# A change to a kernel

A Trainium2 kernel in raw Bass. Each change is traced through the code before it is run; then its result is given, and at the end why.

## The inputs

From the reference program:

~~~python
kernel_name = 'mk_seq_postln_d1_jaxref_r8_15ba76'
_drawn_inputs = setup_inputs
def setup_inputs(seed: int=0):
    np.random.seed(seed)
    _w = jnp.asarray
    def _L0_attn_setup():
        import jax, jax.numpy as jnp
        import numpy as np
        D_MODEL = 256
        N_HEADS = 16
        SEQ_LEN = 256
        BATCH = 2
        BIAS_MAX = 8.0
        def alibi_bias(n_heads, seq_len, dtype):
            pos = jnp.arange(1 - seq_len, 1, dtype=dtype)
            m = jnp.arange(1, n_heads + 1, dtype=dtype) * (BIAS_MAX / n_heads)
            slopes = 1.0 / 2.0 ** m
            return pos[None, :] * slopes[:, None]
        key = jax.random.key(seed)
        k1, k2, k3 = jax.random.split(key, 3)
        s = 1.0 / np.sqrt(D_MODEL)
        x = jax.random.normal(k1, (BATCH, SEQ_LEN, D_MODEL), dtype=jnp.float32)
        Wqkv = jax.random.normal(k2, (3 * D_MODEL, D_MODEL), dtype=jnp.float32) * s
        b_qkv = jnp.zeros((3 * D_MODEL,), dtype=jnp.float32)
        Wout = jax.random.normal(k3, (D_MODEL, D_MODEL), dtype=jnp.float32) * s
        b_out = jnp.zeros((D_MODEL,), dtype=jnp.float32)
        return {'x': x, 'Wqkv': Wqkv, 'b_qkv': b_qkv, 'Wout': Wout, 'b_out': b_out}
    _L0_attn_in = _L0_attn_setup()
    def _L0_ffn_setup():
        import jax, jax.numpy as jnp
        import numpy as np
        TOP_K = 8
        key = jax.random.key(seed)
        k0, k1, k2, k3, k4 = jax.random.split(key, 5)
        B, S, H = (1, 128, 256)
        E, I = (64, 96)
        return {'hidden_states': jax.random.normal(k0, (B, S, H), dtype=jnp.float32), 'gate_w': jax.random.normal(k1, (E, H), dtype=jnp.float32) * 0.02, 'w1': jax.random.normal(k2, (E, H, I), dtype=jnp.float32) * 0.02, 'w3': jax.random.normal(k3, (E, H, I), dtype=jnp.float32) * 0.02, 'w2': jax.random.normal(k4, (E, I, H), dtype=jnp.float32) * 0.02}
    _L0_ffn_in = _L0_ffn_setup()
    _d = {'L0_attn_x': _L0_attn_in['x'], 'L0_attn_Wqkv': _L0_attn_in['Wqkv'], 'L0_attn_b_qkv': _L0_attn_in['b_qkv'], 'L0_attn_Wout': _L0_attn_in['Wout'], 'L0_attn_b_out': _L0_attn_in['b_out'], 'L0_ffn_gate_w': _L0_ffn_in['gate_w'], 'L0_ffn_w1': _L0_ffn_in['w1'], 'L0_ffn_w3': _L0_ffn_in['w3'], 'L0_ffn_w2': _L0_ffn_in['w2']}
    _x0 = _d['L0_attn_x']
    _d['L0_attn_x'] = jax.random.normal(jax.random.fold_in(jax.random.key(seed), 1), (2, 512, 256), dtype=_x0.dtype)
    del _x0
    return _d
def setup_inputs(seed=0):
    import zlib
    import numpy as np
    out = dict(_drawn_inputs(seed))
    spreads = {'L0_attn_b_qkv': (0.0, 0.1), 'L0_attn_b_out': (0.0, 0.1)}
    factors = {'L0_ffn_gate_w': 8.0, 'L0_ffn_w1': 8.0, 'L0_ffn_w3': 8.0, 'L0_ffn_w2': 8.0}
    for name, (base, spread) in spreads.items():
        noise = np.random.default_rng([zlib.crc32(name.encode()), seed]).standard_normal(out[name].shape)
        drawn = base * np.exp(spread * noise) if base else spread * noise
        out[name] = jnp.asarray(drawn.astype(out[name].dtype))
    for name, factor in factors.items():
        out[name] = (out[name] * factor).astype(out[name].dtype)
    return out
~~~

## The kernel

This version passes the check below. Parts that the changes do not touch are left out, as marked.

~~~python
from contextlib import ExitStack
import numpy as np
import concourse.bass as bass
from concourse import mybir
F32 = mybir.dt.float32
BF16 = mybir.dt.bfloat16
F16 = mybir.dt.float16
I32 = mybir.dt.int32
U32 = mybir.dt.uint32
ALU = mybir.AluOpType
ACT = mybir.ActivationFunctionType
AX = mybir.AxisListType
P = 128
NEG = -1.0e30
# ... lines 15 to 20 stand in the diff
    slopes = (np.float32(1.0) / np.float32(2.0) ** m).astype(np.float32)
    bias = slopes[:, None] * pos[None, :]
# ... lines 23 to 28 left out
def layer(nc, x, w_qkv, b_qkv, w_out, b_out, gate_w, w1, w3, w2, out):
    B, S, D = x.shape
    H, HD = 16, D // 16
    E, _, I = w1.shape
    TOPK = 8
    T = B * S // P
    TB = S // P
    KC = D // P
    G = 4
    UNITS = B * H // G
    NT = E + (B * S * TOPK - E) // P + 1
    ROUNDS = NT + GR
    EPS = 1e-5
    x_tiles = x.rearrange("b (t p) d -> p (b t) d", p=P)
    out_tiles = out.rearrange("b (t p) d -> (b t) p d", p=P)
    with ExitStack() as ctx:
        def sem(name):
            return ctx.enter_context(nc.semaphore(name))
        def dram(name, shape, dt):
            return nc.dram_tensor(name, shape, dt, kind="Internal").ap()
# ... lines 49 to 51 left out
        x1_d = dram("x1_d", (B * S, D), F32)
        y_d = dram("y_d", (NT * P, D), F32)
        def sb(name, shape, dt, c=ctx):
            return c.enter_context(nc.sbuf_tensor(name, shape, dt))
        w13 = sb("w13", [P, E, 2, KC, I], F32)
        X = sb("X", [P, T, D], F32)
        ident = sb("ident", [P, P], F32)
        identb = sb("identb", [P, P], BF16)
        stats = sb("stats", [P, T, 6], F32)
# ... lines 61 to 66 stand in the diff
        VH = HD + 1
        V = sb("V", [P, T, H * VH + 16], F32, att)
        WoT = sb("WoT", [P, 4, D], F32, att)
# ... lines 70 to 75 stand in the diff
        xT = sb("xT", [P, KC, B * S], F32, pro)
        qk_f = sb("qk_f", [P, 2, S], F32, pro)
        qk_r = sb("qk_r", [P, 2, S], F32, pro)
# ... lines 79 to 85 stand in the diff
        pro.close()
        PT = sb("PT", [P, PRING, 2, S], F32, att)
# ... lines 88 to 127 stand in the diff
        silu = sb("silu", [P, 2, I], F32)
        act_a = sb("act_a", [P, 2, I], F32)
        aT = sb("aT", [I, 2, P], F32)
        yo = sb("yo", [P, 4, D], F32)
        ps = ctx.enter_context(nc.psum_tensor("ps", [P, 8, 512], F32))
        x_in = [sem(f"x_in{b}") for b in range(B)]
        wqkv_in = sem("wqkv_in"); bias_in = sem("bias_in"); wo_in = sem("wo_in"); rows_in = sem("rows_in")
        consts = sem("consts"); pads = sem("pads")
        pe_job = sem("pe_job"); act_job = sem("act_job"); dve_job = sem("dve_job")
        part1 = sem("part1"); rest1 = sem("rest1"); part2 = sem("part2"); part3 = sem("part3")
        pieces_out = [sem(f"pieces_out{i}") for i in range(2)]
        stack_in = [sem(f"stack_in{i}") for i in range(4)]
# ... lines 140 to 151 stand in the diff
        a_ready = sem("a_ready"); aT_ps = sem("aT_ps"); aT_ready = sem("aT_ready"); y_ps = sem("y_ps")
        yo_ready = sem("yo_ready"); y_out = [sem(f"y_out{i}") for i in range(4)]
        row_in = [sem(f"row_in{i}") for i in range(8)]
        wk_ready = sem("wk_ready"); rows_used = sem("rows_used"); fin_ready = sem("fin_ready"); out_done = sem("out_done")
        dve_step = sem("dve_step"); pool_step = sem("pool_step")
        jobs = [("wT", 0), ("wT", 1), ("wT", 2)]
# ... lines 158 to 161 left out
        qk_jobs = [j for j in jobs if j[0] == "qk"]
        def evacuated(eng, i):
# ... lines 164 to 203 stand in the diff
        def _(sp):
            sp.dma_start(w_raw[:, :, :], w_qkv.rearrange("(r p) d -> p r d", p=P)).then_inc(wqkv_in, 16)
# ... lines 206 to 223 left out
            def read_stack(u):
                b, g = divmod(u, 4)
                for r in (4 * b + 2 * (g // 2), 4 * b + 2 * (g // 2) + 1):
                    sp.wait_ge(pieces_out[r % 2], 48 * (r // 2 + 1))
                if u >= 4:
                    sp.wait_ge(b_done, (u - 3) * 8)
                h0 = G * (g % 2)
                for dst, m in ((Qs, g // 2), (Ks, 2 + g // 2)):
                    sp.dma_start(dst[0:96, g, :, :],
                                 stack_d[b, m, h0 * HD:(h0 + G) * HD, :, :].rearrange("(h d) j t -> (d j) h t", d=HD)
                                 ).then_inc(stack_in[g], 16)
            def load_w13(n):
                e = slice(4 * n, 4 * n + 4)
                for j, w in enumerate((w1, w3)):
                    sp.dma_start(w13[:, e, j, :, :].rearrange("p e c i -> p e (c i)"),
                                 w[e].rearrange("e (p c) i -> p e (c i)", c=KC)).then_inc(w13_in, 16)
            for r in range(len(qk_jobs)):
                write_pieces(r)
# ... lines 242 to 256 stand in the diff
                    sp.dma_start(y_d[t * P:(t + 1) * P, :], yo[:, t % 4, :]).then_inc(y_out[t % 4], 16)
            for t in range(T):
# ... lines 259 to 262 left out
        def _(pool):
            n = 0
            def step(ins):
                nonlocal n
                n += 1
                ins.then_inc(pool_step, 1)
                pool.wait_ge(pool_step, n)
# ... lines 270 to 287 left out
            for r in range(len(qk_jobs)):
                pool.wait_ge(part2, r + 1)
                if r >= 2:
# ... lines 291 to 325 stand in the diff
                if i >= NG:
                    pool.wait_ge(t_ps, i + 1 - NG)
# ... lines 328 to 339 left out
        def _(act):
# ... lines 341 to 353 left out
            for i, j in enumerate(jobs):
                if j[0] in on_act:
                    job(i)
                elif j[0] == "qk":
# ... lines 358 to 362 left out
                    act.copy(qk_p[:, r % 2, 1, :], qk_r[:, r % 2, :]).then_inc(part2, 1)
                    r += 1
# ... lines 365 to 372 stand in the diff
                if n >= PRING:
# ... lines 374 to 376 left out
            def heads_out(u):
                act.wait_ge(pv_done, 8 * (u + 1))
# ... lines 379 to 405 stand in the diff
            act.copy(te_row[:, 0:NT], ps[0:1, 6, 0:NT]).then_inc(te_out, 1)
            act.wait_ge(oh_used, T * TOPK)
            act.copy(ids[:, 0:NT], ps[:, 7, 0:NT]).then_inc(ids_ready, 1)
            def round_(i):
# ... lines 410 to 413 left out
                if i >= 4:
# ... lines 415 to 418 left out
                    act.copy(yo[:, t % 4, :], ps[:, 6 + t % 2, 0:D]).then_inc(yo_ready, 1)
# ... lines 420 to 428 stand in the diff
            n_step = 0
            def step(ins):
                nonlocal n_step
                n_step += 1
                ins.then_inc(dve_step, 1)
                dve.wait_ge(dve_step, n_step)
# ... lines 435 to 442 left out
            for i, j in enumerate(jobs):
# ... lines 444 to 460 left out
                elif j[0] == "v":
                    for t in (2 * j[1], 2 * j[1] + 1):
                        if t == 0:
                            dve.wait_ge(consts, 5)
                        ins = dve.tensor_tensor(V[:, t, 0:H * VH].rearrange("p (h d) -> p h d", d=VH)[:, :, 0:HD],
# ... lines 466 to 482 stand in the diff
                step(dve.tensor_scalar(m3[:, :, 0, :], m, -1.0, None, ALU.mult))
                step(dve.scalar_tensor_tensor(out=rr, in0=m, scalar=-1.0, in1=m3[:, :, 0, :], op0=ALU.mult, op1=ALU.subtract))
                step(dve.tensor_copy(m3[:, :, 1, :], rr))
                dve.tensor_tensor(m3[:, :, 2, :], rr, m3[:, :, 1, :], ALU.subtract).then_inc(mx3_ready, 1)
            def normalise(u):
                b, g = divmod(u, 4)
                dve.wait_ge(rows_ps, u + 1)
                dve.tensor_tensor(ctxT[:, b, g, :], OT[:, :], ps[:, 7, :], ALU.mult).then_inc(ctx_ready, 1)
# ... lines 491 to 501 stand in the diff
            for q in pieces_out:
# ... lines 503 to 552 stand in the diff
            step(dve.tensor_tensor_scan(cnt[:, 1, :], onesf[:, :], cnt[:, 0, :], 0.0, ALU.mult, ALU.add))
            step(dve.tensor_tensor(cnt[:, 2, :], cnt[:, 1, :], cnt[:, 0, :], ALU.subtract))
            step(dve.tensor_scalar(cnt[:, 3, :], cnt[:, 2, :], float(P), 1.0, ALU.mult, ALU.add))
# ... lines 556 to 562 stand in the diff
                ins = dve.max(sl8[:, t, :], Sl[:, t, :])
            step(ins)
            step(dve.tensor_scalar(slot_i[:, :, :], sl8[:, :, :], -1.0, None, ALU.add))
# ... lines 566 to 579 stand in the diff
            step(dve.tensor_reduce(zs[:, 1, :], Wc[:, :, :], AX.X, ALU.add))
# ... lines 581 to 583 left out
            for t in range(T):
                ins = dve.tensor_scalar(Wc[:, t, :], Wc[:, t, :], zs[:, 3, t:t + 1], None, ALU.mult)
            step(ins)
            def round_(i):
# ... lines 588 to 595 left out
                if i >= 1:
                    t = i - 1
# ... lines 598 to 612 stand in the diff
                    n = t * TOPK + k
# ... lines 614 to 616 left out
                    dve.scalar_tensor_tensor(out=X[:, t, :], in0=rows[:, n % 8, :], scalar=wk[:, t, k:k + 1], in1=X[:, t, :],
                                             op0=ALU.mult, op1=ALU.add).then_inc(rows_used, 1)
                dve.wait_ge(rows_used, (t + 1) * TOPK)
                step(dve.bn_stats(stats[:, t, :], X[:, t, :]))
                step(dve.bn_aggr(mv[:, t, :], stats[:, t, :]))
                dve.tensor_scalar(rstd[:, t:t + 1], mv[:, t, 1:2], EPS, None, ALU.add).then_inc(ln_var, 1)
                dve.wait_ge(ln_sd, t + 2)
                step(dve.reciprocal(rstd[:, t:t + 1], rstd[:, t:t + 1]))
                dve.tensor_scalar(X[:, t, :], X[:, t, :], mv[:, t, 0:1], rstd[:, t:t + 1],
                                  ALU.subtract, ALU.mult).then_inc(fin_ready, 1)
        @block.tensor
        def _(pe):
            pe.wait_ge(consts, 1)
            pe.wait_ge(wqkv_in, 16)
            for i, j in enumerate(jobs):
                kind, bank = j[0], ps[:, i % 8, :]
# ... lines 633 to 661 left out
                else:
                    for c in range(KC):
                        last = pe.transpose(bank[:, c * E:(c + 1) * E], gate_raw[:, c * P:(c + 1) * P], ident[0:E, 0:E])
                last.then_inc(pe_job, 1)
            for i in range(len(jobs) - 8, len(jobs)):
# ... lines 667 to 700 stand in the diff
                    pe.wait_ge(ot_ready, u)
                for hp in range(2):
                    n = u * 8 + 2 * kb + hp
                    pe.wait_ge(exp_done, n + 1)
                    for j in range(2):
                        h = 2 * hp + j
                        last = pe.matmul(ps[32 * h:32 * h + 32, 6, kb * P:S],
                                         V[:, b * TB + kb, (G * g + h) * VH:(G * g + h) * VH + 32],
                                         PT[:, n % PRING, j, 0:S - kb * P], start=(kb == 0), stop=(kb == TB - 1))
                    last.then_inc(pv_done, 1)
            def max_rows(u):
                pe.wait_ge(mx3_ready, u + 1)
                misc_free(pe, "T", u)
                for i in range(TB):
                    last = pe.matmul(ps[0:3 * G, 7, i * P:(i + 1) * P],
                                     mx3[:, u % 2, i, :, :].rearrange("p j h -> p (j h)"), identb[:, :], start=True, stop=True)
                last.then_inc(mT_ps, 1)
            def sums(u):
                pe.wait_ge(ot_ready, u + 1)
                misc_free(pe, "S", u)
                for i in range(TB):
# ... lines 722 to 794 stand in the diff
            e = {}
# ... lines 796 to 829 left out
def kernel(**inputs):
# ... lines 831 to 836 left out
    for name in _INS:
        a = _np.ascontiguousarray(inputs[name])
        arrays[f"in_{name}_dram"] = a
        args.append(nc.dram_tensor(f"in_{name}_dram", a.shape, _mybir.dt.from_np(a.dtype), kind="ExternalInput").ap())
# ... lines 841 to 847 left out
~~~

## The check

Each version is built for the chip and then run in the instruction-level simulator with its race detector on. The run must end, and the outputs must be finite and agree with the reference within bounds. A version can fail by a data race, a semaphore race, a deadlock, NaN or inf, wrong values, a read of memory that it has not written, or a refusal by the build. The simulator fills memory that was never written with NaN and refuses most reads of bytes that still belong to an earlier tile.

## Change 1, to the kernel above

~~~diff
--- before.py
+++ after.py
@@ -15,6 +15,7 @@
 SLOTS = 3
 GR = 4
 PRING = 4
+OR = 8
 def alibi_rows(heads, seq):
     pos = np.arange(1 - seq, 1, dtype=np.float32)
     m = np.arange(1, heads + 1, dtype=np.float32) * np.float32(8.0 / heads)
@@ -61,6 +62,18 @@
         mv = sb("mv", [P, T, 2], F32)
         rstd = sb("rstd", [P, T], F32)
         gateT = sb("gateT", [P, KC, E], F32)
+        x1T = sb("x1T", [P, 2, KC, P], F32)
+        L = sb("L", [P, T, E], F32)
+        Sl = sb("Sl", [P, T, E], F32)
+        top8 = sb("top8", [P, T, 8], F32)
+        upper = sb("upper", [P, P], BF16)
+        onesb = sb("onesb", [P, P], BF16)
+        onesf = sb("onesf", [P, E], F32)
+        iota_h = sb("iota_h", [P, P], F16)
+        tok_i = sb("tok_i", [P, T], I32)
+        tok = sb("tok", [P, T], F32)
+        te_row = sb("te_row", [1, ROUNDS], I32)
+        ids = sb("ids", [P, ROUNDS], U32)
         att = ExitStack()
         Qs = sb("Qs", [102, 4, G, S], BF16, att)
         Ks = sb("Ks", [102, 4, G, S], BF16, att)
@@ -70,6 +83,7 @@
         maskA = sb("maskA", [P, P], BF16, att)
         maskB = sb("maskB", [P, P], BF16, att)
         sumsel = sb("sumsel", [P, G], F32, att)
+        bo = sb("bo", [P, D], F32, att)
         pro = ExitStack()
         w_raw = sb("w_raw", [P, 6, D], F32, pro)
         WT = sb("WT", [P, KC, 3 * D], F32, pro)
@@ -79,7 +93,6 @@
         qk_p = sb("qk_p", [P, 2, 3, S], BF16, pro)
         bqk = sb("bqk", [P, 4], F32, pro)
         bv = sb("bv", [P, D], F32, pro)
-        bo = sb("bo", [P, D], F32, pro)
         wo_raw = sb("wo_raw", [P, KC, D], F32, pro)
         wo_pad = sb("wo_pad", [P, KC, H * 32], F32, pro)
         gate_raw = sb("gate_raw", [E, D], F32, pro)
@@ -88,40 +101,27 @@
         ctxT = sb("ctxT", [P, B, 4, S], F32, att)
         OT = sb("OT", [P, S], F32, att)
         rsum = sb("rsum", [P, TB, G], F32, att)
-        rsum32 = sb("rsum32", [P, TB, G, 32], F32, att)
         mx = sb("mx", [P, 2, TB, G], F32, att)
         mr = sb("mr", [P, 2, TB, G], F32, att)
         mx3 = sb("mx3", [P, 2, TB, 3, G], BF16, att)
         mT = sb("mT", [3 * G, 2, S], BF16, att)
         att.close()
         w2s = sb("w2s", [I, E, D], F32)
-        x1T = sb("x1T", [P, 2, KC, P], F32)
-        L = sb("L", [P, T, E], F32)
         Wc = sb("Wc", [P, T, E], F32)
-        Sl = sb("Sl", [P, T, E], F32)
         Mk = sb("Mk", [P, T, E], BF16)
-        top8 = sb("top8", [P, T, 8], F32)
         sl8 = sb("sl8", [P, T, 8], F32)
         slot_u = sb("slot_u", [P, T, 8], U32)
         slot_i = sb("slot_i", [P, T, 8], I32)
         part_i = sb("part_i", [P, 2, T, 8], I32)
         part_f = sb("part_f", [P, 2, T, 8], F32)
-        upper = sb("upper", [P, P], BF16)
-        onesb = sb("onesb", [P, P], BF16)
-        onesf = sb("onesf", [P, E], F32)
-        iota_f = sb("iota_f", [P, P], F32)
-        iota_h = sb("iota_h", [P, P], F16)
-        tok = sb("tok", [P, T], F32)
         cnt = sb("cnt", [P, 4, E], F32)
         cnt_i = sb("cnt_i", [P, 2, E], I32)
         te = sb("te", [P, E + 1], F32)
-        te_row = sb("te_row", [1, ROUNDS], I32)
-        ids = sb("ids", [P, ROUNDS], U32)
         zs = sb("zs", [P, 4, T], F32)
         wk = sb("wk", [P, T, 8], F32)
-        junk = sb("junk", [P, E], F32)
-        ohA = sb("ohA", [P, 4, P], F16)
-        ohB = sb("ohB", [P, 4, P], F16)
+        junk = sb("junk", [P, 4, E], F32)
+        ohA = sb("ohA", [P, OR, P], F16)
+        ohB = sb("ohB", [P, OR, P], F16)
         NG = 4
         gx = sb("gx", [P, NG, D], F32)
         gxT = sb("gxT", [P, 2, KC, P], F32)
@@ -140,12 +140,12 @@
         a_done = sem("a_done"); max_done = sem("max_done"); mx3_ready = sem("mx3_ready"); mT_ps = sem("mT_ps")
         mT_ready = sem("mT_ready"); mrow_in = [sem(f"mrow_in{i}") for i in range(4)]
         b_done = sem("b_done"); exp_done = sem("exp_done"); pv_done = sem("pv_done"); ot_ready = sem("ot_ready")
-        sums_ps = sem("sums_ps"); rsum_ready = sem("rsum_ready"); rsum32_ready = sem("rsum32_ready"); rows_ps = sem("rows_ps"); ctx_ready = sem("ctx_ready"); proj_ps = sem("proj_ps"); y_ready = sem("y_ready")
+        sums_ps = sem("sums_ps"); rsum_ready = sem("rsum_ready"); rows_ps = sem("rows_ps"); ctx_ready = sem("ctx_ready"); proj_ps = sem("proj_ps"); y_ready = sem("y_ready")
         ln_sd = sem("ln_sd"); ln_var = sem("ln_var"); x1_ready = sem("x1_ready"); x1_out = sem("x1_out")
         w13_in = sem("w13_in"); w2_in = sem("w2_in")
         r_xT_ps = sem("r_xT_ps"); r_xT = sem("r_xT"); r_log_ps = sem("r_log_ps"); r_log = sem("r_log")
         mask_ready = sem("mask_ready"); pos_ps = sem("pos_ps"); shifted = sem("shifted"); exps = sem("exps")
-        oh_ready = sem("oh_ready"); oh_used = sem("oh_used"); te_ready = sem("te_ready"); te_ps = sem("te_ps")
+        xb_ready = sem("xb_ready"); parts_ready = sem("parts_ready"); ohA_ready = sem("ohA_ready"); ohB_ready = sem("ohB_ready"); oh_used = sem("oh_used"); te_ready = sem("te_ready"); te_ps = sem("te_ps")
         te_out = sem("te_out"); ids_ready = sem("ids_ready")
         gx_in = [sem(f"gx_in{i}") for i in range(NG)]
         t_ps = sem("t_ps"); gxT_ready = sem("gxT_ready"); gu_ps = sem("gu_ps"); silu_ready = sem("silu_ready")
@@ -164,40 +164,39 @@
             mine = jobs[i][0] in on_act
             n = sum((j[0] in on_act) == mine for j in jobs[:i + 1])
             eng.wait_ge(act_job if mine else dve_job, n)
-        uses = []
-        for u in range(2):
-            uses += [("A", u * 8 + n) for n in range(8)]
+        uses = [("A", n) for n in range(16)]
         for u in range(UNITS):
-            for i in range(TB):
+            for n in range(8):
                 if u + 2 < UNITS:
-                    uses += [("A", (u + 2) * 8 + 2 * i + hp) for hp in range(2)]
-                uses += [("B", u * 8 + 2 * i + hp) for hp in range(2)]
-        slot_of = {use: n % SLOTS for n, use in enumerate(uses)}
+                    uses.append(("A", (u + 2) * 8 + n))
+                uses.append(("B", u * 8 + n))
+        both = len(uses) - 16
+        slot_of = {use: n % SLOTS if n < both else n % 2 for n, use in enumerate(uses)}
+        def slot_read(eng, use):
+            kind, i = use
+            eng.wait_ge(max_done if kind == "A" else exp_done, i + 1)
         def slot_free(eng, use):
-            n = uses.index(use)
-            if n >= SLOTS:
-                kind, i = uses[n - SLOTS]
-                eng.wait_ge(max_done if kind == "A" else exp_done, i + 1)
+            before = [v for v in uses[:uses.index(use)] if slot_of[v] == slot_of[use]]
+            if before:
+                slot_read(eng, before[-1])
         def slot(use):
             return ps[:, 2 * slot_of[use]:2 * slot_of[use] + 2, :]
+        misc = [("T", 0)]
+        for u in range(UNITS):
+            misc += [("T", u + 1)] if u + 1 < UNITS else []
+            misc += [("S", u - 1), ("L", u - 1)] if u else []
+        misc += [("S", UNITS - 1), ("L", UNITS - 1)]
         def misc_free(eng, kind, i):
             n = misc.index((kind, i))
             if n:
                 k, j = misc[n - 1]
-                eng.wait_ge({"T": mT_ready, "S": rsum_ready, "L": ctx_ready, "O": y_ready}[k], j + 1)
-        misc = [("T", 0)]
-        for u in range(UNITS):
-            for i in range(TB):
-                if i == 0 and u + 1 < UNITS:
-                    misc.append(("T", u + 1))
-                if i == 2 and u >= 1:
-                    misc.append(("S", u - 1))
-                if i == 3 and u >= 1:
-                    misc.append(("L", u - 1))
-                if u == 5:
-                    misc.append(("O", i))
-        misc += [("S", UNITS - 1), ("L", UNITS - 1)]
-        misc += [("O", TB + i) for i in range(TB)]
+                eng.wait_ge({"T": mT_ready, "S": rsum_ready, "L": ctx_ready}[k], j + 1)
+        def router_T(t):
+            return ps[:, 4, t % 2 * KC * P:(t % 2 + 1) * KC * P]
+        def router_L(t):
+            return ps[:, 5, t % 2 * E:(t % 2 + 1) * E]
+        def proj_bank(t):
+            return ps[:, 4 + t % 2 if t < TB else t % TB, 0:D]
         block = ctx.enter_context(nc.Block())
         rows = w13[:, 0:8, :, :, :].rearrange("p e j c i -> p e (j c i)")[:, :, 0:D]
         @block.sync
@@ -242,15 +241,19 @@
                 if r % 2 == 0 and 2 <= r <= 4:
                     read_stack(r - 2)
                     read_stack(r - 1)
-            for u in range(4, UNITS):
-                for n in range(4):
-                    load_w13(4 * (u - 4) + n)
-                read_stack(u)
-            sp.wait_ge(y_ready, T)
+            n = 0
+            for u in range(UNITS - 1):
+                if u < UNITS - 4:
+                    read_stack(u + 4)
+                for k in range(8):
+                    if n < E // 4 and k % 2 == 0:
+                        sp.wait_ge(b_done, u * 8 + k + 1)
+                        load_w13(n)
+                        n += 1
             sp.wait_ge(x1_ready, T)
+            sp.dma_start(x1_d.rearrange("(t p) d -> p t d", p=P), X[:, :, :]).then_inc(x1_out, 16)
             for n in range(8):
                 sp.dma_start(w2s[:, 8 * n:8 * n + 8, :], w2[8 * n:8 * n + 8].rearrange("e i d -> i e d")).then_inc(w2_in, 16)
-            sp.dma_start(x1_d.rearrange("(t p) d -> p t d", p=P), X[:, :, :]).then_inc(x1_out, 16)
             for g in range(1, ROUNDS // GR):
                 for t in range(GR * g - 4, GR * g):
                     sp.wait_ge(yo_ready, t + 1)
@@ -291,35 +294,30 @@
                     pool.wait_ge(pieces_out[r % 2], 48 * (r // 2))
                 pool.tensor_tensor(qk_p[:, r % 2, 2, :], qk_r[:, r % 2, :], qk_p[:, r % 2, 1, :],
                                    ALU.subtract).then_inc(part3, 1)
-            def spread(u):
-                pool.wait_ge(rsum_ready, u + 1)
-                if u:
-                    pool.wait_ge(rows_ps, u)
-                pool.tensor_copy(rsum32[:, :, :, :], rsum[:, :, :].unsqueeze(3).broadcast_to((P, TB, G, 32))
-                                 ).then_inc(rsum32_ready, 1)
-            for u in range(UNITS):
-                pool.wait_ge(mT_ready, u + 1)
-                for j in range(3):
-                    pool.dma_start(Qs[99 + j:100 + j, u % 4, :, :], mT[G * j:G * j + G, u % 2, :]).then_inc(mrow_in[u % 4], 16)
-                if u >= 2:
-                    spread(u - 2)
-            spread(UNITS - 2)
-            spread(UNITS - 1)
-            pool.wait_ge(x1_ready, T)
+            pool.wait_ge(bias_in, 48)
+            pool.wait_ge(pe_job, jobs.index(("xT", B - 1, KC - 1)) + 1)
+            for t in range(T):
+                pool.tensor_tensor(X[:, t, :], X[:, t, :], bo[:, :], ALU.add).then_inc(xb_ready, 1)
             step(pool.memset(upper[:, :], 1.0))
             pool.affine_select(out=upper[:, :], in_=upper[:, :], compare_op=ALU.is_gt, fill=0.0, base=0,
                                pattern=[[1, P]], channel_multiplier=-1).then_inc(consts, 1)
             pool.memset(onesb[:, :], 1.0).then_inc(consts, 1)
             pool.memset(onesf[:, :], 1.0).then_inc(consts, 1)
-            pool.iota(slot_i[:, :, :].rearrange("p a b -> p (a b)")[:, 0:T], pattern=[[P, T]], base=0,
-                      channel_multiplier=1).then_inc(pool_step, 1)
+            pool.iota(tok_i[:, :], pattern=[[P, T]], base=0, channel_multiplier=1).then_inc(pool_step, 1)
             pool.memset(te_row[:, NT:ROUNDS].bitcast(F32), 0.0).then_inc(consts, 1)
             pool.memset(ids[:, NT:ROUNDS].bitcast(F32), 0.0).then_inc(consts, 1)
             pool.iota(ids[:, 0:NT].bitcast(I32), pattern=[[1, NT]], base=0, channel_multiplier=0).then_inc(pool_step, 1)
             n += 2
             pool.wait_ge(pool_step, n)
-            pool.tensor_copy(tok[:, :], slot_i[:, :, :].rearrange("p a b -> p (a b)")[:, 0:T]).then_inc(consts, 1)
+            pool.tensor_copy(tok[:, :], tok_i[:, :]).then_inc(consts, 1)
             pool.tensor_copy(iota_h[:, :], ids[:, 0:NT].bitcast(I32)).then_inc(consts, 1)
+            pool.wait_ge(parts_ready, 1)
+            for n in range(T * TOPK):
+                t, k = divmod(n, TOPK)
+                if n >= OR:
+                    pool.wait_ge(oh_used, n - OR + 1)
+                pool.tensor_scalar(ohA[:, n % OR, :], iota_h[:, :], part_f[:, 0, t, k:k + 1], None,
+                                   ALU.is_equal).then_inc(ohA_ready, 1)
             pool.wait_ge(x1_out, 16)
             pool.wait_ge(ids_ready, 1)
             for i in range(ROUNDS):
@@ -365,8 +363,12 @@
             def max_rows(u):
                 act.wait_ge(mT_ps, u + 1)
                 if u >= 2:
-                    act.wait_ge(mrow_in[(u - 2) % 4], 48 * ((u - 2) // 4 + 1))
+                    act.wait_ge(mrow_in[(u - 2) % 4], 16 * 3 * ((u - 2) // 4 + 1))
                 act.copy(mT[:, u % 2, :], ps[0:3 * G, 7, :]).then_inc(mT_ready, 1)
+            def max_rows_out(u):
+                act.wait_ge(mT_ready, u + 1)
+                for j in range(3):
+                    act.dma_start(Qs[99 + j:100 + j, u % 4, :, :], mT[G * j:G * j + G, u % 2, :]).then_inc(mrow_in[u % 4], 16)
             def probs(u, kb, hp):
                 n = u * 8 + 2 * kb + hp
                 act.wait_ge(b_done, n + 1)
@@ -379,27 +381,42 @@
                 if u >= 1:
                     act.wait_ge(ctx_ready, u)
                 act.copy(OT[:, :], ps[:, 6, :]).then_inc(ot_ready, 1)
+            def deviation(b):
+                act.wait_ge(ln_var, b + 1)
+                act.activation(rstd[:, b * TB:(b + 1) * TB], rstd[:, b * TB:(b + 1) * TB], ACT.Sqrt).then_inc(ln_sd, 1)
+            def token_columns(t):
+                act.wait_ge(r_xT_ps, t + 1)
+                if t >= 2:
+                    act.wait_ge(r_log_ps, t - 1)
+                act.copy(x1T[:, t % 2, :, :].rearrange("p c n -> p (c n)"), router_T(t)).then_inc(r_xT, 1)
             act.wait_ge(pe_job, len(jobs))
             act.wait_ge(part3, len(qk_jobs))
             for q in pieces_out:
                 act.wait_ge(q, 48 * len(qk_jobs) // 2)
             max_rows(0)
+            max_rows_out(0)
             for u in range(UNITS):
-                if u + 1 < UNITS:
-                    max_rows(u + 1)
                 for kb in range(TB):
                     for hp in range(2):
                         probs(u, kb, hp)
+                    if kb == 0 and u + 1 < UNITS:
+                        max_rows(u + 1)
+                        max_rows_out(u + 1)
                     if kb == 0 and u >= 1:
                         heads_out(u - 1)
+                    if u == UNITS - 1:
+                        if kb == 0:
+                            deviation(0)
+                        elif kb == 2:
+                            token_columns(0)
+                            token_columns(1)
+                        elif kb == 3:
+                            token_columns(2)
+                            token_columns(3)
             heads_out(UNITS - 1)
-            act.wait_ge(ln_var, 1)
-            act.activation(rstd[:, :], rstd[:, :], ACT.Sqrt).then_inc(ln_sd, 1)
-            for t in range(T):
-                act.wait_ge(r_xT_ps, t + 1)
-                if t >= 2:
-                    act.wait_ge(r_log_ps, t - 1)
-                act.copy(x1T[:, t % 2, :, :].rearrange("p c n -> p (c n)"), ps[:, t % 2, 0:KC * P]).then_inc(r_xT, 1)
+            deviation(1)
+            for t in range(TB, T):
+                token_columns(t)
             act.wait_ge(shifted, 1)
             act.activation(Wc[:, :, :], Wc[:, :, :], ACT.Exp).then_inc(exps, 1)
             act.wait_ge(te_ps, 1)
@@ -420,9 +437,8 @@
             for g in range(ROUNDS // GR):
                 for i in range(GR * g, GR * g + GR):
                     round_(i)
-            act.wait_ge(ln_var, 2)
             for t in range(T):
-                act.wait_ge(ln_var, t + 2)
+                act.wait_ge(ln_var, t + 3)
                 act.activation(rstd[:, t:t + 1], rstd[:, t:t + 1], ACT.Sqrt).then_inc(ln_sd, 1)
         @block.vector
         def _(dve):
@@ -466,17 +482,13 @@
                                                 bank[:, (t % 2) * D:(t % 2) * D + D].rearrange("p (h d) -> p h d", d=HD),
                                                 bv[:, :].rearrange("p (h d) -> p h d", d=HD), ALU.add)
                     ins.then_inc(dve_job, 1)
-            for t in range(T):
-                ins = dve.tensor_tensor(X[:, t, :], X[:, t, :], bo[:, :], ALU.add)
-            step(ins)
-            def row_max(u, i):
-                for hp in range(2):
-                    n = u * 8 + 2 * i + hp
-                    dve.wait_ge(a_done, n + 1)
-                    if i == 0 and hp == 0 and u >= 2:
-                        dve.wait_ge(mT_ps, u - 1)
-                    dve.tensor_reduce(mx[:, u % 2, i, 2 * hp:2 * hp + 2], slot(("A", n))[:, :, 0:(i + 1) * P],
-                                      AX.X, ALU.max).then_inc(max_done, 1)
+            def row_max(u, i, hp):
+                n = u * 8 + 2 * i + hp
+                dve.wait_ge(a_done, n + 1)
+                if i == 0 and hp == 0 and u >= 2:
+                    dve.wait_ge(mT_ps, u - 1)
+                dve.tensor_reduce(mx[:, u % 2, i, 2 * hp:2 * hp + 2], slot(("A", n))[:, :, 0:(i + 1) * P],
+                                  AX.X, ALU.max).then_inc(max_done, 1)
             def max_parts(u):
                 m, rr, m3 = mx[:, u % 2], mr[:, u % 2], mx3[:, u % 2]
                 dve.wait_ge(max_done, 8 * (u + 1))
@@ -491,11 +503,31 @@
             def invert(u):
                 dve.wait_ge(sums_ps, u + 1)
                 if u:
-                    dve.wait_ge(rsum32_ready, u)
+                    dve.wait_ge(rows_ps, u)
                 dve.reciprocal(rsum[:, :, :].rearrange("p t h -> p (t h)"), ps[:, 7, 0:TB * G]).then_inc(rsum_ready, 1)
             def residual(t):
                 dve.wait_ge(proj_ps, t + 1)
-                dve.tensor_tensor(X[:, t, :], ps[:, 7, 0:D], X[:, t, :], ALU.add).then_inc(y_ready, 1)
+                dve.wait_ge(xb_ready, t + 1)
+                dve.tensor_tensor(X[:, t, :], proj_bank(t), X[:, t, :], ALU.add).then_inc(y_ready, 1)
+                dve.wait_ge(y_ready, t + 1)
+                step(dve.bn_stats(stats[:, t, :], X[:, t, :]))
+            def variance(b):
+                for t in range(b * TB, (b + 1) * TB):
+                    ins = dve.bn_aggr(mv[:, t, :], stats[:, t, :])
+                step(ins)
+                dve.tensor_scalar(rstd[:, b * TB:(b + 1) * TB], mv[:, b * TB:(b + 1) * TB, 1], EPS, None, ALU.add).then_inc(ln_var, 1)
+            def first_norm(b):
+                dve.wait_ge(ln_sd, b + 1)
+                step(dve.reciprocal(rstd[:, b * TB:(b + 1) * TB], rstd[:, b * TB:(b + 1) * TB]))
+                for t in range(b * TB, (b + 1) * TB):
+                    dve.tensor_scalar(X[:, t, :], X[:, t, :], mv[:, t, 0:1], rstd[:, t:t + 1],
+                                      ALU.subtract, ALU.mult).then_inc(x1_ready, 1)
+            def route(t):
+                dve.wait_ge(r_log_ps, t + 1)
+                step(dve.tensor_copy(L[:, t, :], router_L(t)))
+                step(dve.max(top8[:, t, :], L[:, t, :]))
+                dve.match_replace(out=Sl[:, t, :], in_to_replace=top8[:, t, :], in_values=L[:, t, :],
+                                  imm_value=-3.0e38).then_inc(r_log, 1)
             dve.wait_ge(pe_job, len(jobs))
             dve.wait_ge(act_job, sum(j[0] in on_act for j in jobs))
             dve.wait_ge(part3, len(qk_jobs))
@@ -503,50 +535,41 @@
                 dve.wait_ge(q, 48 * len(qk_jobs) // 2)
             for u in range(2):
                 for i in range(TB):
-                    row_max(u, i)
+                    row_max(u, i, 0)
+                    row_max(u, i, 1)
                 max_parts(u)
             for u in range(UNITS):
                 for i in range(TB):
                     if u + 2 < UNITS:
-                        row_max(u + 2, i)
+                        row_max(u + 2, i, 0)
                     if i == 2 and u >= 1:
                         invert(u - 1)
                     if i == 3 and u >= 1:
                         normalise(u - 1)
-                    if u == 5:
+                    if u + 2 < UNITS:
+                        row_max(u + 2, i, 1)
+                    if u == UNITS - 2:
                         residual(i)
                 if u + 2 < UNITS:
                     max_parts(u + 2)
+                if u == UNITS - 2:
+                    variance(0)
+                    first_norm(0)
+            for t in range(TB):
+                route(t)
             invert(UNITS - 1)
             normalise(UNITS - 1)
-            for i in range(TB):
-                residual(TB + i)
-            def statistics(t):
-                step(dve.bn_stats(stats[:, t, :], X[:, t, :]))
-                dve.bn_aggr(mv[:, t, :], stats[:, t, :])
-            dve.wait_ge(y_ready, T)
-            for t in range(T):
-                step(dve.bn_stats(stats[:, t, :], X[:, t, :]))
-            for t in range(T):
-                ins = dve.bn_aggr(mv[:, t, :], stats[:, t, :])
-            step(ins)
-            dve.tensor_scalar(rstd[:, :], mv[:, :, 1], EPS, None, ALU.add).then_inc(ln_var, 1)
-            dve.wait_ge(ln_sd, 1)
-            step(dve.reciprocal(rstd[:, :], rstd[:, :]))
-            for t in range(T):
-                dve.tensor_scalar(X[:, t, :], X[:, t, :], mv[:, t, 0:1], rstd[:, t:t + 1],
-                                  ALU.subtract, ALU.mult).then_inc(x1_ready, 1)
-            for t in range(T):
-                dve.wait_ge(r_log_ps, t + 1)
-                step(dve.tensor_copy(L[:, t, :], ps[:, 2 + t % 2, 0:E]))
-                step(dve.max(top8[:, t, :], L[:, t, :]))
-                dve.match_replace(out=Sl[:, t, :], in_to_replace=top8[:, t, :], in_values=L[:, t, :],
-                                  imm_value=-3.0e38).then_inc(r_log, 1)
+            for t in range(TB, T):
+                residual(t)
+            variance(1)
+            first_norm(1)
+            for t in range(TB, T):
+                route(t)
             dve.wait_ge(r_log, T)
             dve.tensor_tensor(Mk[:, :, :], Sl[:, :, :], L[:, :, :], ALU.not_equal).then_inc(mask_ready, 1)
             dve.tensor_tensor(Wc[:, :, :], L[:, :, :], top8[:, :, 0:1].broadcast_to((P, T, E)), ALU.subtract).then_inc(shifted, 1)
             dve.wait_ge(pos_ps, 2)
-            step(dve.tensor_scalar(cnt_i[:, 0, :], ps[:, 5, 0:E], float(P - 1), None, ALU.add))
+            step(dve.tensor_scalar(cnt_i[:, 0, :], ps[:, 1, 0:E], float(P - 1), None, ALU.add))
             step(dve.tensor_scalar(cnt_i[:, 1, :], cnt_i[:, 0, :], 7, None, ALU.logical_shift_right))
             step(dve.tensor_copy(cnt[:, 0, :], cnt_i[:, 1, :]))
             dve.wait_ge(consts, 12)
@@ -556,7 +579,7 @@
             step(dve.tensor_scalar(te[:, 0:E], cnt[:, 1, :], tok[:, 0:1], None, ALU.is_le))
             step(dve.tensor_reduce(te[:, E:E + 1], te[:, 0:E], AX.X, ALU.add))
             dve.tensor_scalar(te[:, 0:1], te[:, E:E + 1], float(E - 1), None, ALU.min).then_inc(te_ready, 1)
-            step(dve.tensor_tensor(Sl[:, :, :], ps[:, 4, :].rearrange("p (t e) -> p t e", e=E),
+            step(dve.tensor_tensor(Sl[:, :, :], ps[:, 0, :].rearrange("p (t e) -> p t e", e=E),
                                    cnt[:, 3:4, :].broadcast_to((P, T, E)), ALU.add))
             step(dve.tensor_tensor(Sl[:, :, :], Sl[:, :, :], Mk[:, :, :], ALU.mult))
             for t in range(T):
@@ -566,14 +589,14 @@
             dve.tensor_copy(slot_u[:, :, :], slot_i[:, :, :])
             dve.tensor_scalar(part_i[:, 0], slot_i[:, :, :], P - 1, None, ALU.bitwise_and)
             step(dve.tensor_scalar(part_i[:, 1], slot_i[:, :, :], 7, None, ALU.logical_shift_right))
-            step(dve.tensor_copy(part_f[:, :, :, :], part_i[:, :, :, :]))
+            dve.tensor_copy(part_f[:, :, :, :], part_i[:, :, :, :]).then_inc(parts_ready, 1)
+            dve.wait_ge(parts_ready, 1)
             for n in range(T * TOPK):
                 t, k = divmod(n, TOPK)
-                if n >= 4:
-                    dve.wait_ge(oh_used, n - 3)
-                dve.tensor_scalar(ohA[:, n % 4, :], iota_h[:, :], part_f[:, 0, t, k:k + 1], None, ALU.is_equal)
-                dve.tensor_scalar(ohB[:, n % 4, :], iota_h[:, :], part_f[:, 1, t, k:k + 1], tok[:, t:t + 1],
-                                  ALU.is_equal, ALU.mult).then_inc(oh_ready, 1)
+                if n >= OR:
+                    dve.wait_ge(oh_used, n - OR + 1)
+                dve.tensor_scalar(ohB[:, n % OR, :], iota_h[:, :], part_f[:, 1, t, k:k + 1], tok[:, t:t + 1],
+                                  ALU.is_equal, ALU.mult).then_inc(ohB_ready, 1)
             dve.wait_ge(exps, 1)
             step(dve.tensor_reduce(zs[:, 0, :], Wc[:, :, :], AX.X, ALU.add))
             step(dve.tensor_tensor(Wc[:, :, :], Wc[:, :, :], Mk[:, :, :], ALU.mult))
@@ -598,15 +621,16 @@
                     dve.wait_ge(silu_ready, t + 1)
                     dve.tensor_tensor(act_a[:, t % 2, :], silu[:, t % 2, :], ps[:, 2 + t % 2, I:2 * I],
                                       ALU.mult).then_inc(a_ready, 1)
+                if i % 2 == 0 and i < 2 * T * TOPK:
+                    t, k = divmod(i // 2, TOPK)
+                    if i >= 8:
+                        dve.wait_ge(wk_ready, i // 2 - 3)
+                    dve.scalar_tensor_tensor(out=junk[:, i // 2 % 4, :], in0=Sl[:, t, :], scalar=sl8[:, t, k:k + 1],
+                                             in1=Wc[:, t, :], op0=ALU.is_equal, op1=ALU.mult,
+                                             accum_out=wk[:, t, k:k + 1]).then_inc(wk_ready, 1)
             for g in range(ROUNDS // GR):
                 for i in range(GR * g, GR * g + GR):
                     round_(i)
-            for t in range(T):
-                for k in range(TOPK):
-                    if k or t:
-                        dve.wait_ge(wk_ready, t * TOPK + k)
-                    dve.scalar_tensor_tensor(out=junk[:, :], in0=Sl[:, t, :], scalar=sl8[:, t, k:k + 1], in1=Wc[:, t, :],
-                                             op0=ALU.is_equal, op1=ALU.mult, accum_out=wk[:, t, k:k + 1]).then_inc(wk_ready, 1)
             dve.wait_ge(wk_ready, T * TOPK)
             for t in range(T):
                 for k in range(TOPK):
@@ -667,34 +691,32 @@
                 evacuated(pe, i)
             pe.wait_ge(consts, 5)
             pe.wait_ge(rows_in, 32)
-            def scores_A(u, i):
+            def scores_A(u, i, hp):
                 s = u % 4
-                if i == 0:
+                if i == 0 and hp == 0:
                     pe.wait_ge(stack_in[s], 32 * (u // 4 + 1))
-                for hp in range(2):
-                    n = u * 8 + 2 * i + hp
-                    slot_free(pe, ("A", n))
-                    dst = slot(("A", n))
-                    for j in range(2):
-                        h = 2 * hp + j
-                        pe.matmul(dst[:, j, 0:(i + 1) * P], Qs[0:99, s, h, i * P:(i + 1) * P], Ks[0:99, s, h, 0:(i + 1) * P],
-                                  start=True, stop=False)
-                        last = pe.matmul(dst[:, j, i * P:(i + 1) * P], identb[:, :], maskA[:, :], start=False, stop=True)
-                    last.then_inc(a_done, 1)
-            def scores_B(u, kb):
+                n = u * 8 + 2 * i + hp
+                slot_free(pe, ("A", n))
+                dst = slot(("A", n))
+                for j in range(2):
+                    h = 2 * hp + j
+                    pe.matmul(dst[:, j, 0:(i + 1) * P], Qs[0:99, s, h, i * P:(i + 1) * P], Ks[0:99, s, h, 0:(i + 1) * P],
+                              start=True, stop=False)
+                    last = pe.matmul(dst[:, j, i * P:(i + 1) * P], identb[:, :], maskA[:, :], start=False, stop=True)
+                last.then_inc(a_done, 1)
+            def scores_B(u, kb, hp):
                 s = u % 4
-                if kb == 0:
+                if kb == 0 and hp == 0:
                     pe.wait_ge(mrow_in[s], 48 * (u // 4 + 1))
-                for hp in range(2):
-                    n = u * 8 + 2 * kb + hp
-                    slot_free(pe, ("B", n))
-                    dst = slot(("B", n))
-                    for j in range(2):
-                        h = 2 * hp + j
-                        pe.matmul(dst[:, j, 0:S - kb * P], Ks[:, s, h, kb * P:(kb + 1) * P], Qs[:, s, h, kb * P:S],
-                                  start=True, stop=False)
-                        last = pe.matmul(dst[:, j, 0:P], identb[:, :], maskB[:, :], start=False, stop=True)
-                    last.then_inc(b_done, 1)
+                n = u * 8 + 2 * kb + hp
+                slot_free(pe, ("B", n))
+                dst = slot(("B", n))
+                for j in range(2):
+                    h = 2 * hp + j
+                    pe.matmul(dst[:, j, 0:S - kb * P], Ks[:, s, h, kb * P:(kb + 1) * P], Qs[:, s, h, kb * P:S],
+                              start=True, stop=False)
+                    last = pe.matmul(dst[:, j, 0:P], identb[:, :], maskB[:, :], start=False, stop=True)
+                last.then_inc(b_done, 1)
             def values(u, kb):
                 b, g = divmod(u, 4)
                 if kb == 0 and u:
@@ -722,73 +744,101 @@
                     last = pe.matmul(ps[:, 7, G * i:G * i + G], OT[:, i * P:(i + 1) * P], sumsel[:, :], start=True, stop=True)
                 last.then_inc(sums_ps, 1)
             def factors(u):
-                pe.wait_ge(rsum32_ready, u + 1)
                 misc_free(pe, "L", u)
                 for i in range(TB):
-                    last = pe.transpose(ps[:, 7, i * P:(i + 1) * P], rsum32[:, i, :, :].rearrange("p h r -> p (h r)"), ident[:, :])
+                    for h in range(G):
+                        last = pe.matmul(ps[32 * h:32 * h + 32, 7, i * P:(i + 1) * P],
+                                         rsum[:, i, h:h + 1].broadcast_to((P, 32)), ident[:, :], start=True, stop=True)
                 last.then_inc(rows_ps, 1)
             def project(t):
                 b = t // TB
                 pe.wait_ge(ctx_ready, 4 * (b + 1))
-                misc_free(pe, "O", t)
+                if t < 2:
+                    slot_read(pe, [v for v in uses if slot_of[v] == 2][-1])
+                elif t < TB:
+                    pe.wait_ge(y_ready, t - 1)
                 for g in range(4):
-                    last = pe.matmul(ps[:, 7, 0:D], ctxT[:, b, g, (t % TB) * P:(t % TB + 1) * P], WoT[:, g, :],
+                    last = pe.matmul(proj_bank(t), ctxT[:, b, g, (t % TB) * P:(t % TB + 1) * P], WoT[:, g, :],
                                      start=(g == 0), stop=(g == 3))
                 last.then_inc(proj_ps, 1)
-            for i in range(TB):
-                scores_A(0, i)
-            for i in range(TB):
-                scores_A(1, i)
-            max_rows(0)
-            for u in range(UNITS):
-                for i in range(TB):
-                    if i == 0 and u + 1 < UNITS:
-                        max_rows(u + 1)
-                    if u + 2 < UNITS:
-                        scores_A(u + 2, i)
-                    scores_B(u, i)
-                    if i:
-                        values(u, i - 1)
-                    if i == 2 and u >= 1:
-                        sums(u - 1)
-                    if i == 3 and u >= 1:
-                        factors(u - 1)
-                    if u == 5:
-                        project(i)
-                values(u, TB - 1)
-            sums(UNITS - 1)
-            factors(UNITS - 1)
-            for i in range(TB):
-                project(TB + i)
-            pe.wait_ge(y_ready, T)
-            for t in range(T):
+            def turn(t):
                 pe.wait_ge(x1_ready, t + 1)
                 if t >= 2:
                     pe.wait_ge(r_xT, t - 1)
                 for c in range(KC):
-                    last = pe.transpose(ps[:, t % 2, c * P:(c + 1) * P], X[:, t, c * P:(c + 1) * P], ident[:, :])
+                    last = pe.transpose(router_T(t)[:, c * P:(c + 1) * P], X[:, t, c * P:(c + 1) * P], ident[:, :])
                 last.then_inc(r_xT_ps, 1)
+            def logits(t):
                 pe.wait_ge(r_xT, t + 1)
                 if t >= 2:
                     pe.wait_ge(r_log, t - 1)
                 for c in range(KC):
-                    last = pe.matmul(ps[:, 2 + t % 2, 0:E], x1T[:, t % 2, c, :], gateT[:, c, :], start=(c == 0), stop=(c == KC - 1))
+                    last = pe.matmul(router_L(t), x1T[:, t % 2, c, :], gateT[:, c, :], start=(c == 0), stop=(c == KC - 1))
                 last.then_inc(r_log_ps, 1)
+            for i in range(TB):
+                for hp in range(2):
+                    scores_A(0, i, hp)
+            for i in range(TB):
+                if i == 2:
+                    max_rows(0)
+                for hp in range(2):
+                    scores_A(1, i, hp)
+            for u in range(UNITS):
+                for i in range(TB):
+                    for hp in range(2):
+                        if u + 2 < UNITS:
+                            scores_A(u + 2, i, hp)
+                        scores_B(u, i, hp)
+                    if i == 0 and u + 1 < UNITS:
+                        max_rows(u + 1)
+                    if i:
+                        values(u, i - 1)
+                    elif u:
+                        values(u - 1, TB - 1)
+                    if i == 1 and u >= 1:
+                        sums(u - 1)
+                    if i == 2 and u >= 1:
+                        factors(u - 1)
+                    if u == UNITS - 2:
+                        project(i)
+                    if u == UNITS - 1:
+                        if i == 1:
+                            turn(0)
+                            turn(1)
+                        elif i == 2:
+                            logits(0)
+                            logits(1)
+                        elif i == 3:
+                            turn(2)
+                            turn(3)
+            values(UNITS - 1, TB - 1)
+            logits(2)
+            logits(3)
+            sums(UNITS - 1)
+            factors(UNITS - 1)
+            for t in range(TB, T):
+                project(t)
+            for t in range(TB, T, 2):
+                turn(t)
+                turn(t + 1)
+                logits(t)
+                logits(t + 1)
             pe.wait_ge(consts, 12)
             pe.wait_ge(mask_ready, 1)
             for t in range(T):
                 for q in range(t + 1):
-                    last = pe.matmul(ps[:, 4, t * E:(t + 1) * E], upper[:, :] if q == t else onesb[:, :], Mk[:, q, :],
+                    last = pe.matmul(ps[:, 0, t * E:(t + 1) * E], upper[:, :] if q == t else onesb[:, :], Mk[:, q, :],
                                      start=(q == 0), stop=(q == t))
             last.then_inc(pos_ps, 1)
             for q in range(T):
-                last = pe.matmul(ps[:, 5, 0:E], onesb[:, :], Mk[:, q, :], start=(q == 0), stop=(q == T - 1))
+                last = pe.matmul(ps[:, 1, 0:E], onesb[:, :], Mk[:, q, :], start=(q == 0), stop=(q == T - 1))
             last.then_inc(pos_ps, 1)
             pe.wait_ge(te_ready, 1)
             pe.matmul(ps[0:1, 6, 0:NT], te[:, 0:1], ident[:, :], start=True, stop=True).then_inc(te_ps, 1)
             for n in range(T * TOPK):
-                pe.wait_ge(oh_ready, n + 1)
-                pe.matmul(ps[:, 7, 0:NT], ohA[:, n % 4, :], ohB[:, n % 4, :], start=(n == 0),
+                pe.wait_ge(ohA_ready, n + 1)
+                pe.wait_ge(ohB_ready, n + 1)
+                pe.matmul(ps[:, 7, 0:NT], ohA[:, n % OR, :], ohB[:, n % OR, :], start=(n == 0),
                           stop=(n == T * TOPK - 1)).then_inc(oh_used, 1)
             pe.wait_ge(te_out, 1)
             pe.wait_ge(w13_in, 16 * 2 * E // 4)
~~~

### Trace

1. Hunks in order.
- Constants: `OR = 8`.
- SBUF: `x1T`, `L`, `Sl`, `top8`, `upper`, `onesb`, `onesf`, `iota_h`, `tok`, `te_row`, `ids` move ahead of `att`, and `tok_i` comes there; `bo` goes from `pro` to `att`; `rsum32` and `iota_f` go; `junk`, `ohA`, `ohB` grow.
- Semaphores: `rsum32_ready` and `oh_ready` go; `xb_ready`, `parts_ready`, `ohA_ready`, `ohB_ready` come.
- Slots: per-half order, the last 16 uses on slots 0 and 1; new `misc`; `router_T` in bank 4, `router_L` in bank 5, `proj_bank`.
- SP: w13 loads paced by `b_done`; `x1_d` stored before the w2 loads.
- Pool: adds `bo` to X, makes the constants early, builds `ohA`.
- ACT: issues the mT DMAs; `deviation(b)` runs twice; `token_columns`; the last loop waits `ln_var` at t + 3.
- DVE: halves of `row_max`, `variance`, `first_norm`, `route`; `wk` inside the rounds.
- PE: `factors` by matmul, `project`, `turn`, `logits`; position matmuls in banks 0 and 1.

2. Space. With T=8, TB=4, UNITS=8, NT=128, ROUNDS=132, the base is w13 98304 + X 8192 + ident, identb, stats, mv, rstd, gateT 1568 + moved tensors about 8288 = 116352. The att head is 32768 + 9216 + 4096 + 528 + 1024 = 47632. The pro part is 18432 + 16384 + 8208 = 43024, so 207008 in all. After att: 116352 + 65536 + (2048 + 1024 + 768 + 1024 + 1024 + 512 + 260 + 128 + 256 + 1024 + 4096 + 4096 + 2048 + 3072 + 1024 + 4096 = 26500) = 208388. The Trainium skill's SBUF page gives about 208 KiB, 212992. Both fit, by about 5,800 and 4,400 bytes.

3. Do the moved tensors meet live att bytes? They lie ahead of `att`, so the early writes of `upper`, `x1T` and `L` touch nothing of Qs or V. `w2s` overlays Qs, V, PT and bo, and is loaded after `sp.wait_ge(x1_ready, T)`. That follows every residual, hence every project and attention read. Closed.

4. Pool's add of `bo`. It waits `bias_in` 48 and the last xT job, so PE has finished reading X; `residual(t)` waits `xb_ready` t + 1. The `consts` count is 5 before and upper, onesb, onesf, te_row, ids, tok, iota_h after: 12, as the waits expect. The `step` counter rises by two for the two iotas. `for n in range(T * TOPK)` overwrites that counter; whether later pool lines call `step` is left out.

5. Slots. `uses` has 16 + 96 + 16 = 128 entries, `both` = 112. Index 110 is A63 in slot 2; index 111 is B47 in slot 0; B48 gets slot 0 and waits `exp_done` 48; B49 gets slot 1 and waits on B46. `project(0)` waits `max_done` 64, so banks 4 and 5 are free. A middle trip, u=1: A24 waits on B6, B8 on A23, A25 on B7 (n=7 needs `pv_done` 4, from `values(0, 1)`), B9 on A24. No cycle.

6. Bank 7 order. PE issues T0, T1, T2, S0, L0, T3, and so on, which is `misc`. At u=1, `sums(0)` needs `ot_ready` 1, given by `heads_out(0)` after `values(0, 3)` at i=0. `invert(0)` follows row_max A28, issued at i=2 ahead of `factors(0)`; `normalise(0)` follows A30, issued at i=3 after it. Consistent.

7. `factors`. The stationary `rsum[:, i, h:h + 1].broadcast_to((P, 32))` against `ident` gives rsum[n] in 32 rows at 32h, four quadrants. Each `start=True` clears bits and not data (the Trainium skill, PSUM page), and the column ranges differ. Values match the old transpose.

8. Last unit. `deviation(0)` runs after `heads_out(6)`, which needs `ctx_ready` 6 from u=6; `first_norm(0)` then lets `turn(0)` go. `logits(0)` waits `token_columns(0)`, after B(7,2) which PE issued earlier. `logits(2)` waits `r_log` 1, from `route(0)` after `normalise(6)`. No cycle. `project(4)` waits `ctx_ready` 8, which implies that every exp has read banks 0 to 3.

9. Does PE write bank 4 while ACT reads it? `turn(0)` ends with `r_xT_ps` 1, and `token_columns(0)` waits only `act.wait_ge(r_xT_ps, t + 1)`, so it may read columns 0 to 255 of bank 4. `turn(1)` writes columns 256 to 511 of the same bank after only `pe.wait_ge(x1_ready, t + 1)`; its `r_xT` wait starts at t = 2. Nothing orders that ACT read with that PE write. The PSUM page states that two engines on one bank and quadrant collide even at disjoint columns. The old code alternated banks 0 and 1. The same holds in bank 5 for `logits(1)` against DVE's read in `route(0)`. In the first pair ACT may arrive late, at kb=2, so overlap depends on timing, but in the second half `deviation(1)` leaves ACT waiting right at `token_columns(4)` while `turn(5)` follows.

10. Final layer norm counts. ACT now raises `ln_sd` in `deviation(0)` and `deviation(1)`, so it stands at 2 before the last loop, and sqrt t brings it to t + 3. The ACT wait was raised to `ln_var` t + 3 to match DVE's two earlier increments. The DVE line in the unchanged region is still `dve.wait_ge(ln_sd, t + 2)`. At t=0 it asks for 2, which already holds; at t=1 it asks for 3, given by sqrt 0; at t=7 it asks for 9, given by sqrt 6. So `dve.reciprocal(rstd[:, t:t + 1], rstd[:, t:t + 1])` never waits for the sqrt of its own column.

11. Could something else order them? The ACT sqrt waits DVE's variance write (`ln_var` t + 3). The reciprocal comes next on DVE with only the stale wait in between. ACT reads and writes rstd[t] while DVE reads and writes it: unordered on every schedule. It cannot hang, since the wait is too low and not too high.

12. The one-hots and `wk`. `ohA` slot n % 8 is rewritten after `oh_used` n - 7, and PE waits both ready counts. `wk` takes rounds 0, 2, ..., 126 for its 64 entries, with `junk` reused after `wk_ready` n - 3. Both close.

13. Weighing: the stale `ln_sd` wait is certain, on the same bytes of `rstd`; the shared banks 4 and 5 are a bank conflict met earlier if it is caught. Both are unordered accesses by two engines. The forecast is a data race; wrong values would come only if the detector missed both.

Verdict before the run: it fails with a data race (chance of passing: 3 in 100).

### Result

The version failed with a data race.

~~~text
PsumBankConflict: PSUM bank conflict (core 0): DVE READ(ps) and the earlier PE WRITE(ps) both use PSUM bank 5, partitions 0-31, and nothing orders them: the earlier instruction is PE instruction #890 and engine DVE is only synchronized with PE instructions through #888.
Prior Instruction I-5560 :  PE Matmult out=[dt.float32@ps_set+2624:[[4096, 128], [1, 64]]] in=[dt.float32@gateT_set+64:[[128, 128], [1, 64]], dt.float32@x1T_set+384:[[512, 128], [1, 128]]] start_tensor_calc=False stop_tensor_calc=True tile_size=(128, 128) tile_position=(0, 0)  update:S[r_log_ps]++1
Current Instruction I-2800 : DVE TensorCopy wait:S[r_log_ps]>=1 out=[dt.float32@L_set:[[512, 128], [1, 64]]] in=[dt.float32@ps_set+2560:[[4096, 128], [1, 64]]]  update:S[dve_step]++1
~~~

## Trying a fix

Step 9 found it: `route(0)` reads bank 5 columns 0 to 63 at `r_log_ps` 1 (PE through #888) while #890 of `logits(1)` writes columns 64 to 127. Alternating banks per tile cures banks 4 and 5; steps 10 and 11 give the `ln_sd` count, mended too.

~~~diff
--- before.py
+++ after.py
@@ -193,7 +193,7 @@
                 eng.wait_ge({"T": mT_ready, "S": rsum_ready, "L": ctx_ready}[k], j + 1)
         def router_T(t):
-            return ps[:, 4, t % 2 * KC * P:(t % 2 + 1) * KC * P]
+            return ps[:, 4 + t % 2, 0:KC * P]
         def router_L(t):
-            return ps[:, 5, t % 2 * E:(t % 2 + 1) * E]
+            return ps[:, 4 + t % 2, KC * P:KC * P + E]
         def proj_bank(t):
             return ps[:, 4 + t % 2 if t < TB else t % TB, 0:D]
@@ -645,5 +645,5 @@
                 step(dve.bn_aggr(mv[:, t, :], stats[:, t, :]))
                 dve.tensor_scalar(rstd[:, t:t + 1], mv[:, t, 1:2], EPS, None, ALU.add).then_inc(ln_var, 1)
-                dve.wait_ge(ln_sd, t + 2)
+                dve.wait_ge(ln_sd, t + 3)
                 step(dve.reciprocal(rstd[:, t:t + 1], rstd[:, t:t + 1]))
                 dve.tensor_scalar(X[:, t, :], X[:, t, :], mv[:, t, 0:1], rstd[:, t:t + 1],
@@ -765,5 +765,5 @@
                 pe.wait_ge(x1_ready, t + 1)
                 if t >= 2:
-                    pe.wait_ge(r_xT, t - 1)
+                    pe.wait_ge(r_log, t - 1)
                 for c in range(KC):
                     last = pe.transpose(router_T(t)[:, c * P:(c + 1) * P], X[:, t, c * P:(c + 1) * P], ident[:, :])
~~~

Each tile keeps one bank: `logits(t)` already waits for ACT's copy, and `turn(t)` now waits for DVE's read two tiles back. The new risk is a cycle at `turn(2)`, but `route(0)` needs only `logits(0)` and `factors(6)`, both issued earlier. Columns 256 to 319 fit the bank. Sqrt t brings `ln_sd` to t + 3. What remains is a fault in the later stages, which the first run never reached. Chance of passing: 84 in 100.

The patched version passed the check.

The run confirms that the patch cures the bank conflict, with no cycle; it was not run on a chip. `factors(6)` in turn follows `sums(6)` through `invert(6)`, and `logits(0)` follows `first_norm(0)` through `turn(0)` and `token_columns(0)`; none of these waits for `turn(2)`. `turn(t)` gives up its overlap with DVE's read two tiles back, and the `r_log` wait in `logits` is now redundant. The `ln_sd` hunk was not tested alone.

## Why change 1 failed

The deciding rule is that two engines may not use one PSUM bank and quadrant at once, even at disjoint columns; it comes from the message and the Trainium skill's PSUM page. Before the change, neighbouring tiles' router products lay in banks 2 and 3, so a wait two tiles back was enough.

On a chip. A chip would be harmed when the accesses overlap: that page measures `PSUM_COLLISION` and wrong reads even at disjoint columns. Not run on a chip.

The trace in hindsight. The forecast was right. Step 9 decided it, naming `logits(1)` against `route(0)` in bank 5.

Step 9 is false on its first pair: "Nothing orders that ACT read with that PE write." ACT reaches `token_columns(0)` after `probs(7, 2, 1)`, whose `b_done` comes from scores that PE issues after `turn(1)`. That read therefore follows that write, and the step's "so overlap depends on timing" is false too. The unordered bank 4 pairs include `turn(3)` against `token_columns(2)`.

Step 2: "about 8288" is 8544, and "3072" for `silu` and `act_a` is 1536. The totals become 207264 and 207108, not 207008 and 208388; both still fit.

The stale `ln_sd` wait of steps 10 and 11 follows from the printed counts, but no run reported it: the first stopped earlier, and the patched version waits t + 3. Step 5's `pv_done` 4 and step 4's `consts` total rest partly on left-out lines.

To carry over. When two tiles are packed side by side into one PSUM bank, check that waits, direct or through other work, order the producer's write of the second and the other engine's read of the first, whichever comes first, since disjoint columns still collide. When a semaphore gains early increments, recount the later waits on both sides.
